# A change to a kernel

A Trainium2 kernel in raw Bass. Each change is traced through the code before it is run; then its result is given, and at the end why.

## The inputs

From the reference program:

~~~python
kernel_name = 'mk_conv_seq_d4_conv_nchw384_r2_b30434'
~~~

The reference program's inputs, by name, type and shape:

~~~text
x: float32 [2, 192, 112, 112]
L0_conv_qkv_w: float32 [192, 576]
L0_conv_proj_w: float32 [192, 192]
L0_conv_proj_b: float32 [192]
L0_conv_ln1_g: float32 [192]
L0_conv_ln1_b: float32 [192]
L0_conv_ln2_g: float32 [192]
L0_conv_ln2_b: float32 [192]
L0_conv_fc1_w: float32 [192, 768]
L0_conv_fc1_b: float32 [768]
L0_conv_fc2_w: float32 [768, 192]
L0_conv_fc2_b: float32 [192]
L1_conv_fusion_w: float32 [192, 384]
L1_conv_fusion_b: float32 [192]
L1_conv_ln_w: float32 [192]
L1_conv_ln_b: float32 [192]
L2_conv_dw_w: float32 [192, 1, 7, 7]
L2_conv_dw_b: float32 [192]
L2_conv_ln_w: float32 [192]
L2_conv_ln_b: float32 [192]
L2_conv_w1: float32 [192, 768]
L2_conv_b1: float32 [768]
L2_conv_grn_gamma: float32 [768]
L2_conv_grn_beta: float32 [768]
L2_conv_w2: float32 [768, 192]
L2_conv_b2: float32 [192]
L3_conv_w_lk: float32 [192, 1, 13, 13]
L3_conv_w_b0: float32 [192, 1, 5, 5]
L3_conv_w_b1: float32 [192, 1, 7, 7]
L3_conv_w_b2: float32 [192, 1, 7, 7]
L3_conv_w_b3: float32 [192, 1, 3, 3]
L3_conv_w_b4: float32 [192, 1, 3, 3]
L3_conv_w_b5: float32 [192, 1, 3, 3]
L3_conv_bn_gamma: float32 [7, 192]
L3_conv_bn_beta: float32 [7, 192]
L3_conv_bn_mean: float32 [7, 192]
L3_conv_bn_var: float32 [7, 192]
~~~

## The kernel

This version passes the check below. Parts that the changes do not touch are left out, as marked.

~~~python
import concourse.bass as bass
from concourse import mybir
from contextlib import ExitStack
F32 = mybir.dt.float32
ALU = mybir.AluOpType
ACT = mybir.ActivationFunctionType
AX = mybir.AxisListType
C = 192
KC = 2
CH = C // KC
HID = 4 * C
MC = HID // 128
IMG, BY, BX = 2, 14, 7
HW = 112
PER = BY * BX
NB = IMG * PER
NS = IMG * BY
NH, HD = 8, 24
ROW = HW * 8
KW = 13
GP = 40
GROWS = 32
GSZ = GROWS * GP
GRUN = 24 * GP
# ... lines 25 to 27 left out
WRAPC = 6
class Step:
    def __init__(self, g, j, unroll):
        self.g, self.j, self.unroll = g, j, unroll
    def back(self, lag):
        return Step(self.g, self.j - lag, self.unroll)
# ... lines 34 to 39 stand in the diff
    def reached(self, k):
        return not self.fixed or self.n >= k
    def inside(self, count):
        return not self.fixed or 0 <= self.n < count
    def buf(self, ring):
        return self.j % ring
    def turn(self, ring):
        return self.g * (self.unroll // ring) + self.j // ring
# ... lines 48 to 56 left out
def at_hand(eng, value):
    return value if isinstance(value, int) else eng.snap(eng.to_reg(value))
def view(ap, dims, shift=0):
    return bass.AP(ap.tensor, ap.offset + shift, [list(ap.ap[0])] + [list(d) for d in dims])
def at(ap, i):
    return ap[:, bass.ds(i, 1)].rearrange("p o c -> p (o c)")
class Scope:
    def __init__(self, nc, tag, stack):
        self.nc, self.tag, self.stack = nc, tag, stack
    def sb(self, name, shape):
        return self.stack.enter_context(self.nc.sbuf_tensor(f"{self.tag}_{name}", shape, F32))
# ... lines 68 to 71 left out
def prepare(nc, a, d, stack):
# ... lines 73 to 76 left out
    wt = [s.sb(f"taps{i}", [CH, KC, k, k]) for i, k in enumerate(side)]
    w7 = s.sb("taps7", [CH, KC, 7, 7])
    bn = s.sb("bn", [CH, 4, KC, 7])
    merged = s.sb("merged", [CH, KC, KW, KW])
    inv = s.sb("inv", [CH, KC, 7])
    half = s.sb("half", [CH, KC, 7])
    shift = s.sb("shift", [CH, KC, 7])
    bias = s.sb("bias", [CH, KC])
    zrow = s.sb("zrow", [CH, KC, HW])
    padded = [[s.sb(f"pad{i}{h}", [CH, KC, GSZ]) for h in range(2)] for i in range(2)]
    loaded, var_ok, inv_ok, zeroed, built, biased, stored, chain, cleared = (
        s.sem(x) for x in ("loaded", "var_ok", "inv_ok", "zeroed", "built", "biased", "stored", "chain", "cleared"))
    nload = len(taps) + 1 + 4
    with nc.Block() as block:
        @block.sync
        def _(sp):
            for t, name in zip(wt, taps):
                sp.dma_start(t[:, :, :, :], a["L3_conv_" + name].rearrange("(k p) o y x -> p k (o y) x", k=KC)).then_inc(loaded, 16)
            sp.dma_start(w7[:, :, :, :], a["L2_conv_dw_w"].rearrange("(k p) o y x -> p k (o y) x", k=KC)).then_inc(loaded, 16)
            for i, name in enumerate(("gamma", "beta", "mean", "var")):
                sp.dma_start(bn[:, i, :, :], a["L3_conv_bn_" + name].rearrange("(k p) j -> p k j", k=KC)).then_inc(loaded, 16)
# ... lines 98 to 109 left out
        def _(pool):
# ... lines 111 to 115 left out
            pool.wait_ge(loaded, 16 * nload)
            nc.gpsimd.tensor_scalar(bn[:, 3], bn[:, 3], 1e-5, None, ALU.add).then_inc(var_ok, 1)
# ... lines 118 to 121 left out
        def _(dve):
# ... lines 123 to 127 left out
            dve.wait_ge(loaded, 16 * nload)
            dve.wait_ge(inv_ok, 1)
            dve.wait_ge(cleared, 5)
            then(nc.vector.tensor_tensor(inv[:, :, :], inv[:, :, :], bn[:, 0], ALU.mult))
            then(nc.vector.tensor_tensor(shift[:, :, :], inv[:, :, :], bn[:, 2], ALU.mult))
            then(nc.vector.tensor_tensor(shift[:, :, :], bn[:, 1], shift[:, :, :], ALU.subtract))
            nc.vector.reduce_sum(bias[:, :], shift[:, :, :], AX.X).then_inc(biased, 1)
            for k in range(KC):
                then(nc.vector.tensor_scalar(merged[:, k], wt[0][:, k], inv[:, k, 0:1], None, ALU.mult))
                for j in range(1, 7):
                    lo, st = KW // 2 - side[j] // 2 * dilation[j], dilation[j]
                    sub = merged[:, k, lo:KW - lo:st, lo:KW - lo:st]
                    then(nc.vector.scalar_tensor_tensor(sub, wt[j][:, k], inv[:, k, j:j + 1], sub, ALU.mult, ALU.add))
            for i, (src, side_i) in enumerate(((w7, 7), (merged, KW))):
                off = (KW - side_i) // 2
                for h in range(2):
                    for k in range(KC):
                        rows = padded[i][h][:, k, :].rearrange("p (r g) -> p r g", g=GP)[:, GR0 + off:GR0 + off + side_i]
                        then(nc.vector.tensor_copy(rows[:, :, GC0[h] + off:GC0[h] + off + side_i], src[:, k]))
                        if h:
                            n = WRAPC - off
                            then(nc.vector.tensor_copy(rows[:, :, GWRAP + off:GWRAP + off + n], src[:, k, :, 0:n]))
            nc.vector.nop().then_inc(built, 1)
def attention(nc, a, d, X, PS, stack):
    s = Scope(nc, "att", stack)
    XR, XB = 4, 12
    wqk = s.sb("wqk", [CH, KC, 4, 4, 32])
    wv = s.sb("wv", [CH, KC, C])
    wp = s.sb("wp", [CH, KC, C])
    gb = s.sb("gb", [CH, 2, KC])
    pb = s.sb("pb", [128, C])
    ident = s.sb("ident", [128, 128])
    x = s.sb("x", [128, XR, C])
    st = s.sb("st", [128, 2, 6])
    mv = s.sb("mv", [128, 4, 2])
    ve = s.sb("ve", [128, 2])
    rs = s.sb("rs", [128, 4])
    mhalf = s.sb("mhalf", [128, 1])
    xn = s.sb("xn", [128, 2, C])
# ... lines 167 to 176 stand in the diff
    ot = s.sb("ot", [CH, 2, KC, 128])
# ... lines 178 to 195 stand in the diff
            nc.sync.dma_start(wv[:, :, :], a["L0_conv_qkv_w"].rearrange("(k p) n -> p k n", k=KC)[:, :, 2 * C:3 * C]).then_inc(wloaded, 16)
            nc.sync.dma_start(wp[:, :, :], a["L0_conv_proj_w"].rearrange("(k p) n -> p k n", k=KC)).then_inc(wloaded, 16)
            nc.sync.dma_start(gb[:, 0, :], a["L0_conv_ln1_g"].rearrange("(k p) -> p k", k=KC)).then_inc(wloaded, 16)
            nc.sync.dma_start(gb[:, 1, :], a["L0_conv_ln1_b"].rearrange("(k p) -> p k", k=KC)).then_inc(wloaded, 16)
            nc.sync.dma_start(pb[:, :], a["L0_conv_proj_b"].partition_broadcast(128)).then_inc(wloaded, 16)
            sp.wait_ge(ready, 1)
            for k in range(KC):
                for ch in range(4):
                    src = a["L0_conv_qkv_w"][k * CH:(k + 1) * CH, ch * CH:(ch + 1) * CH].rearrange("p (h e) -> p h e", e=HD)
                    nc.sync.dma_start(wqk[:, k, ch, :, 0:HD], src).then_inc(wloaded, 16)
            def body(t):
                if t.reached(XR):
                    sp.wait_ge(q["xn_ready"], t.n - XR + 1)
                    sp.wait_ge(q["xpb_ready"], t.n - XR + 1)
                sp.dma_start(x[:, t.buf(XR), :], d["x"][bass.ds(t.n, 1)].rearrange("o p c -> (o p) c")).then_inc(loaded[t.buf(XR)], 16)
            run_steps(sp, NB, U, HEAD, 0, body)
        @block.gpsimd
        def _(pool):
            nc.gpsimd.memset(wqk[:, :, :, :, :], 0.0).then_inc(ready, 1)
            nc.gpsimd.memset(mhalf[:, :], -0.5).then_inc(ready, 1)
            nc.gpsimd.memset(ident[:, :], 0.0).then_inc(ready, 1)
            nc.gpsimd.memset(vbd[:, :, :, :, :, :], 0.0).then_inc(ready, 1)
            pool.wait_ge(ready, 4)
            nc.gpsimd.affine_select(out=ident[:, :], in_=ident[:, :], compare_op=ALU.not_equal, fill=1.0, base=0,
                                    pattern=[[-1, 128]], channel_multiplier=1).then_inc(ready, 1)
            pool.wait_ge(wloaded, 16 * 13)
            def body(t):
                if t.inside(NB):
                    reached = at_hand(pool, t.n + 1)
                    pool.wait_ge(ready, READY)
                    pool.wait_ge(q["aggr"], reached)
                    nc.gpsimd.tensor_scalar(ve[:, t.buf(2):t.buf(2) + 1], mv[:, t.buf(4), 1:2], 1e-5, None, ALU.add).then_inc(q["var_ok"], 1)
                    pool.wait_ge(q["var_ok"], t.n + 1)
                    if t.reached(4):
                        pool.wait_ge(q["xn_ready"], t.n - 3)
                    nc.gpsimd.tensor_tensor(rs[:, t.buf(4):t.buf(4) + 1], ve[:, t.buf(2):t.buf(2) + 1], mhalf[:, :], ALU.pow).then_inc(q["rstd"], 1)
                    if t.reached(XB):
                        pool.wait_ge(q["resid"], t.n - XB + 1)
                    nc.gpsimd.tensor_tensor(xpb[:, t.buf(XB), :], x[:, t.buf(XR), :], pb[:, :], ALU.add).then_inc(q["xpb_ready"], 1)
            run_steps(pool, NB, U, HEAD, 0, body)
# ... lines 236 to 260 stand in the diff
                    s4 = psS.rearrange("p h (e m) -> p h e m", e=2)
                    nc.vector.reduce_max(mx[:, b.buf(2), :].rearrange("p (h e) -> p h e", e=2), s4, AX.X).then_inc(q["max"], 1)
                    dve.wait_ge(q["max"], b.n + 1)
                    if b.reached(2):
# ... lines 265 to 277 stand in the diff
                    nc.vector.reciprocal(ri[:, b.buf(2), :].rearrange("p (h e o) -> p h e o", e=2, o=1), o4[:, :, :, HD:HD + 1]).then_inc(q["recip"], 1)
                    dve.wait_ge(q["recip"], b.n + 1)
                    if b.reached(2):
# ... lines 281 to 291 stand in the diff
            act.wait_ge(wloaded, 16 * 13)
            act.wait_ge(ready, READY)
            def body(t):
                b = t.back(2)
                if b.inside(NB):
                    act.wait_ge(q["xt"], b.n + 1)
                    if b.reached(2):
                        act.wait_ge(q["v"], b.n - 1)
                    for k in range(KC):
# ... lines 301 to 306 stand in the diff
                    if b.reached(2):
# ... lines 308 to 326 stand in the diff
                        act.wait_ge(q["proj"], b.n - 1)
                    nc.scalar.activation(ot[:, b.buf(2), :, :], psOT.rearrange("p (k n) -> p k n", k=KC), ACT.Identity).then_inc(q["ot_ready"], 1)
            run_steps(act, NB, U, HEAD, LAG, body)
        @block.tensor
        def _(pe):
# ... lines 332 to 383 stand in the diff
                    if b.reached(1):
                        pe.wait_ge(q["qk_ready"], b.n)
                    for ch in range(4):
                        for k in range(KC):
# ... lines 388 to 393 stand in the diff
                        for k in range(KC):
# ... lines 395 to 408 stand in the diff
        self.nc, self.X, self.eps, self.hring = nc, X, eps, hring
        self.w1 = s.sb("w1", [CH, KC, HID])
        self.b1 = s.sb("b1", [128, MC])
        self.gb = s.sb("gb", [CH, 2, KC])
        self.ident = s.sb("ident", [128, 128])
        self.st = s.sb("st", [128, 2, 6])
        self.mv = s.sb("mv", [128, 2, 2])
        self.ve = s.sb("ve", [128, 2])
        self.rs = s.sb("rs", [128, 2])
        self.mhalf = s.sb("mhalf", [128, 1])
        self.xn = s.sb("xn", [128, 2, C])
        self.h = s.sb("h", [CH, 2, KC, 128])
        self.hid = s.sb("hid", [128, hring, MC, 128])
        self.psU = [PS[:, 2 * i:2 * i + 2, :].rearrange("p b n -> p (b n)") for i in range(2)]
        self.psT = PS[0:CH, 4, 0:256]
        self.q = {x: s.sem(x) for x in ("ready", "loaded", "stats", "aggr", "var_ok", "rstd", "xn_ready", "xt", "h_ready", "up", "hid_ready")}
    def load(self, eng, w, b, g, shift):
        for dst, src in ((self.w1[:, :, :], w.rearrange("(k p) n -> p k n", k=KC)), (self.b1[:, :], b.rearrange("(m p) -> p m", m=MC)),
                         (self.gb[:, 0, :], g.rearrange("(k p) -> p k", k=KC)), (self.gb[:, 1, :], shift.rearrange("(k p) -> p k", k=KC))):
            eng.dma_start(dst, src).then_inc(self.q["loaded"], 16)
    def constants(self, pool):
        self.nc.gpsimd.memset(self.mhalf[:, :], -0.5).then_inc(self.q["ready"], 1)
        self.nc.gpsimd.memset(self.ident[:, :], 0.0).then_inc(self.q["ready"], 1)
        pool.wait_ge(self.q["ready"], 2)
        self.nc.gpsimd.affine_select(out=self.ident[:, :], in_=self.ident[:, :], compare_op=ALU.not_equal, fill=1.0, base=0,
                                     pattern=[[-1, 128]], channel_multiplier=1).then_inc(self.q["ready"], 1)
    def wait_weights(self, eng):
        eng.wait_ge(self.q["loaded"], 16 * 4)
        eng.wait_ge(self.q["ready"], 3)
    def stats(self, dve, b):
        nc, q = self.nc, self.q
        nc.vector.bn_stats(out=self.st[:, b.buf(2), :], in_=at(self.X, b.n)).then_inc(q["stats"], 1)
        reached = at_hand(dve, b.n + 1)
        dve.wait_ge(q["ready"], 3)
        dve.wait_ge(q["stats"], reached)
        nc.vector.bn_aggr(out=self.mv[:, b.buf(2), :], in_=self.st[:, b.buf(2), :]).then_inc(q["aggr"], 1)
    def rstd(self, pool, b):
        nc, q = self.nc, self.q
        one = slice(b.buf(2), b.buf(2) + 1)
        reached = at_hand(pool, b.n + 1)
        pool.wait_ge(q["ready"], 3)
        pool.wait_ge(q["aggr"], reached)
        nc.gpsimd.tensor_scalar(self.ve[:, one], self.mv[:, b.buf(2), 1:2], self.eps, None, ALU.add).then_inc(q["var_ok"], 1)
        pool.wait_ge(q["var_ok"], b.n + 1)
        if b.reached(2):
            pool.wait_ge(q["xn_ready"], b.n - 1)
        nc.gpsimd.tensor_tensor(self.rs[:, one], self.ve[:, one], self.mhalf[:, :], ALU.pow).then_inc(q["rstd"], 1)
    def normalize(self, dve, b):
        nc, q = self.nc, self.q
        dve.wait_ge(q["rstd"], b.n + 1)
        if b.reached(2):
            dve.wait_ge(q["xt"], b.n - 1)
        nc.vector.tensor_scalar(self.xn[:, b.buf(2), :], at(self.X, b.n), self.mv[:, b.buf(2), 0:1], self.rs[:, b.buf(2):b.buf(2) + 1],
                                ALU.subtract, ALU.mult).then_inc(q["xn_ready"], 1)
    def transpose(self, pe, b):
        nc, q = self.nc, self.q
        pe.wait_ge(q["xn_ready"], b.n + 1)
        if b.reached(1):
            pe.wait_ge(q["h_ready"], b.n)
        for k in range(KC):
            last = nc.tensor.transpose(self.psT[:, k * 128:(k + 1) * 128], self.xn[:, b.buf(2), k * CH:(k + 1) * CH], self.ident[:, :])
        last.then_inc(q["xt"], 1)
    def gain(self, act, b):
        nc, q = self.nc, self.q
        act.wait_ge(q["xt"], b.n + 1)
        if b.reached(2):
            act.wait_ge(q["up"], b.n - 1)
        for k in range(KC):
            last = nc.scalar.activation(self.h[:, b.buf(2), k, :], self.psT[:, k * 128:(k + 1) * 128], ACT.Identity,
                                        bias=self.gb[:, 1, k:k + 1], scale=self.gb[:, 0, k:k + 1])
        last.then_inc(q["h_ready"], 1)
    def up(self, pe, b):
        nc, q = self.nc, self.q
        pe.wait_ge(q["h_ready"], b.n + 1)
# ... lines 483 to 496 left out
def mlp(nc, a, d, X, PS, stack):
    s = Scope(nc, "mlp", stack)
    n = NormUp(nc, s, X, PS, 1e-5, 2)
    w2 = s.sb("w2", [128, MC, C])
    b2 = s.sb("b2", [128, C])
    ab = s.sb("ab", [128, 2, C])
    x1 = s.sb("x1", [128, 2, C])
    strip = s.sb("strip", [CH, 2, KC, 8, HW])
    psD = [PS[:, 6 + i, 0:C] for i in range(2)]
# ... lines 506 to 512 stand in the diff
            n.load(sp, a["L0_conv_fc1_w"], a["L0_conv_fc1_b"], a["L0_conv_ln2_g"], a["L0_conv_ln2_b"])
            sp.dma_start(w2[:, :, :], a["L0_conv_fc2_w"].rearrange("(m p) n -> p m n", m=MC)).then_inc(q["w2loaded"], 16)
            sp.dma_start(b2[:, :], a["L0_conv_fc2_b"].partition_broadcast(128)).then_inc(q["w2loaded"], 16)
            for img in range(IMG):
                with sp.Fori(0, BY // 2) as g:
# ... lines 518 to 523 left out
                sp.wait_ge(stored[j], 16 * (NS // 2))
        @block.gpsimd
        def _(pool):
            n.constants(pool)
            pool.wait_ge(q["w2loaded"], 32)
            def body(t):
# ... lines 530 to 541 stand in the diff
                    pool.wait_ge(q["x1_ready"], reached)
                    nc.gpsimd.tensor_copy(at(X, b.n), x1[:, b.buf(2), :]).then_inc(q["kept"], 1)
            run_steps(pool, NB, U, HEAD, LAG, body)
        @block.vector
        def _(dve):
            def body(t):
                b = t.back(1)
                if b.inside(NB):
# ... lines 550 to 556 stand in the diff
                    if b.reached(2):
                        dve.wait_ge(q["x1t"], b.n - 1)
                        dve.wait_ge(q["kept"], b.n - 1)
                    nc.vector.tensor_tensor(x1[:, b.buf(2), :], psD[b.buf(2)], ab[:, b.buf(2), :], ALU.add).then_inc(q["x1_ready"], 1)
            run_steps(dve, NB, U, HEAD, LAG, body)
        @block.scalar
# ... lines 563 to 569 stand in the diff
                        act.wait_ge(stored[b.buf(2 * BX) // BX], b.turn(2 * BX) * 16)
                    for k in range(KC):
                        dst = strip[:, b.buf(2 * BX) // BX, k, :, b.buf(BX) * 16:b.buf(BX) * 16 + 16].rearrange("p r (w c) -> p w r c", w=2)
                        last = nc.scalar.activation(dst, psT1[:, k * 128:(k + 1) * 128].rearrange("p (w r c) -> p w r c", w=2, r=8), ACT.Identity)
                    last.then_inc(q["strip_ready"], 1)
                b = t.back(2)
                if b.inside(NB):
                    n.gain(act, b)
                b = t.back(3)
                if b.inside(NB):
                    if b.reached(2):
                        act.wait_ge(q["down"], b.n - 1)
                    n.gelu(act, b, [[1, 128]], [[1, 128]])
            run_steps(act, NB, U, HEAD, LAG, body)
        @block.tensor
        def _(pe):
# ... lines 586 to 592 stand in the diff
                        pe.wait_ge(q["strip_ready"], b.n)
                    for k in range(KC):
                        last = nc.tensor.transpose(psT1[:, k * 128:(k + 1) * 128], x1[:, b.buf(2), k * CH:(k + 1) * CH], n.ident[:, :])
                    last.then_inc(q["x1t"], 1)
# ... lines 597 to 603 stand in the diff
                        pe.wait_ge(q["x1_ready"], b.n - 1)
                    for m in range(MC):
                        last = nc.tensor.matmul(psD[b.buf(2)], n.hid[:, b.buf(2), m, :], w2[:, m, :], start=(m == 0), stop=(m == MC - 1))
                    last.then_inc(q["down"], 1)
                b = t.back(3)
                if b.inside(NB):
                    n.up(pe, b)
            run_steps(pe, NB, U, HEAD, LAG, body)
def sobel(nc, a, d, X, PS, stack):
    s = Scope(nc, "sobel", stack)
    wf = s.sb("wf", [CH, 2 * KC, C])
    row = s.sb("row", [128, 3, C])
    xin = s.sb("xin", [CH, KC, 10, HW + 2])
    dx = s.sb("dx", [CH, 10, HW])
    sx = s.sb("sx", [CH, 8, HW])
    sm = s.sb("sm", [CH, 2, 10, HW])
    edge = s.sb("edge", [CH, 2 * KC, BX, 128])
    f = s.sb("f", [128, BX, C])
    st = s.sb("st", [128, BX, 6])
    mv = s.sb("mv", [128, BX, 2])
    ve = s.sb("ve", [128, BX])
    rs = s.sb("rs", [128, BX])
    mhalf = s.sb("mhalf", [128, BX])
    loaded = s.sems("loaded", KC)
    q = {x: s.sem(x) for x in ("wloaded", "ready", "dx", "sm1", "sm2", "sx1", "sx2", "sy", "fused", "f", "stats", "aggr", "var_ok",
                               "rstd", "scaled", "normed", "gelu", "added", "stored")}
    U, HEAD, LAG = 2, 2, 1
    def psF(t, j):
        return PS[:, 4 * t.buf(2) + j // 2, j % 2 * 256:j % 2 * 256 + C]
# ... lines 633 to 636 left out
    with nc.Block() as block:
        @block.sync
        def _(sp):
            sp.dma_start(wf[:, :, :], a["L1_conv_fusion_wT"].rearrange("(k p) n -> p k n", p=CH)).then_inc(q["wloaded"], 16)
            for i, name in enumerate(("fusion_b", "ln_w", "ln_b")):
                sp.dma_start(row[:, i, :], a["L1_conv_" + name].partition_broadcast(128)).then_inc(q["wloaded"], 16)
            sp.wait_ge(q["ready"], 2)
            def load(t, img, r):
                for k in range(KC):
# ... lines 646 to 648 left out
                    sp.dma_start(xin[:, k, :, 1:HW + 1], d["x1"][img, k * CH:(k + 1) * CH, r, :]).then_inc(loaded[k], 16)
            def store(t):
                sp.wait_ge(q["added"], t.n + 1)
                sp.dma_start(d["x2"][bass.ds(t.n * BX, BX)].rearrange("b p c -> p b c"), X[:, bass.ds(t.n * BX, BX), :]).then_inc(q["stored"], 16)
            for img in range(IMG):
                for j in range(2):
                    t = Step(0, img * BY + j, 1)
                    load(t, img, slice(8 * j, 8 * j + 10))
                    if t.reached(2):
                        store(t.back(2))
# ... lines 659 to 665 left out
        def _(pool):
            nc.gpsimd.memset(xin[:, :, :, 0:HW + 2:HW + 1], 0.0).then_inc(q["ready"], 1)
            nc.gpsimd.memset(mhalf[:, :], -0.5).then_inc(q["ready"], 1)
            pool.wait_ge(q["ready"], 2)
            def body(t):
                if t.inside(NS):
                    for k in range(KC):
# ... lines 673 to 675 left out
                        nc.gpsimd.tensor_tensor(sm[:, one], sm[:, one], xin[:, k, :, 2:HW + 2], ALU.add).then_inc(q["sm2"], 1)
# ... lines 677 to 679 left out
                        nc.gpsimd.tensor_tensor(in_blocks(KC + k), rows8(sm[:, one, 2:10, :]), rows8(sm[:, one, 0:8, :]), ALU.subtract).then_inc(q["sy"], 1)
                b = t.back(1)
                if b.inside(NS):
                    reached = at_hand(pool, b.n * BX + BX)
                    pool.wait_ge(q["ready"], 2)
                    pool.wait_ge(q["aggr"], reached)
                    nc.gpsimd.tensor_scalar(ve[:, :], mv[:, :, 1], 1e-5, None, ALU.add).then_inc(q["var_ok"], 1)
                    pool.wait_ge(q["var_ok"], b.n + 1)
                    nc.gpsimd.tensor_tensor(rs[:, :], ve[:, :], mhalf[:, :], ALU.pow).then_inc(q["rstd"], 1)
                    pool.wait_ge(q["gelu"], b.n + 1)
                    strip = X[:, bass.ds(b.n * BX, BX), :]
                    nc.gpsimd.tensor_tensor(strip, strip, f[:, :, :], ALU.add).then_inc(q["added"], 1)
            run_steps(pool, NS, U, HEAD, LAG, body)
        @block.vector
        def _(dve):
            dve.wait_ge(q["ready"], 2)
            dve.wait_ge(q["wloaded"], 64)
            def body(t):
                if t.inside(NS):
                    for k in range(KC):
                        b = t.n * KC + k
                        one = (t.j * KC + k) % 2
                        dve.wait_ge(loaded[k], t.n * 16 + 16)
                        if t.reached(1):
                            dve.wait_ge(q["sy"], b - 1)
                        nc.vector.scalar_tensor_tensor(sm[:, one], xin[:, k, :, 1:HW + 1], 2.0, xin[:, k, :, 0:HW], ALU.mult, ALU.add).then_inc(q["sm1"], 1)
                        if t.reached(1) or k:
                            dve.wait_ge(q["sx2"], b)
                        nc.vector.tensor_tensor(dx[:, :, :], xin[:, k, :, 2:HW + 2], xin[:, k, :, 0:HW], ALU.subtract).then_inc(q["dx"], 1)
                        dve.wait_ge(q["dx"], b + 1)
                        nc.vector.scalar_tensor_tensor(sx[:, :, :], dx[:, 1:9, :], 2.0, dx[:, 0:8, :], ALU.mult, ALU.add).then_inc(q["sx1"], 1)
# ... lines 711 to 713 left out
                        nc.vector.tensor_tensor(in_blocks(k), rows8(sx[:, :, :]), rows8(dx[:, 2:10, :]), ALU.add).then_inc(q["sx2"], 1)
                b = t.back(1)
                if b.inside(NS):
                    if b.reached(1):
                        dve.wait_ge(q["added"], b.n)
                    for j in range(BX):
                        if j % 2 == 0:
                            dve.wait_ge(q["fused"], b.n * BX + min(j + 2, BX))
                        nc.vector.tensor_tensor(f[:, j, :], psF(b, j), row[:, 0, :], ALU.add).then_inc(q["f"], 1)
                    for j in range(BX):
                        dve.wait_ge(q["f"], b.n * BX + j + 1)
                        nc.vector.bn_stats(out=st[:, j, :], in_=f[:, j, :]).then_inc(q["stats"], 1)
                    for j in range(BX):
                        reached = at_hand(dve, b.n * BX + j + 1)
                        dve.wait_ge(q["ready"], 2)
                        dve.wait_ge(q["stats"], reached)
                        nc.vector.bn_aggr(out=mv[:, j, :], in_=st[:, j, :]).then_inc(q["aggr"], 1)
                    for j in range(BX):
                        if j == 0:
                            dve.wait_ge(q["aggr"], b.n * BX + BX)
                        nc.vector.scalar_tensor_tensor(f[:, j, :], f[:, j, :], mv[:, j, 0:1], row[:, 1, :], ALU.subtract, ALU.mult).then_inc(q["scaled"], 1)
                    dve.wait_ge(q["rstd"], b.n + 1)
                    for j in range(BX):
                        dve.wait_ge(q["scaled"], b.n * BX + j + 1)
                        nc.vector.scalar_tensor_tensor(f[:, j, :], f[:, j, :], rs[:, j:j + 1], row[:, 2, :], ALU.mult, ALU.add).then_inc(q["normed"], 1)
            run_steps(dve, NS, U, HEAD, LAG, body)
        @block.scalar
        def _(act):
# ... lines 742 to 744 left out
            run_steps(act, NS, U, HEAD, 0, body)
        @block.tensor
        def _(pe):
# ... lines 748 to 757 left out
            run_steps(pe, NS, U, HEAD, 0, body)
def depthwise(nc, tag, taps, bias, X, PS, out, stack):
    s = Scope(nc, tag, stack)
    U, HEAD, LAG, R = 4, 8, 2, 2
# ... lines 762 to 767 left out
    loaded = s.sems("loaded", U)
    q = {x: s.sem(x) for x in ("bloaded", "ready", "mats_a", "mats_b", "xc_ready", "xs_half", "xs_ready", "conv", "result")}
    stored = s.sems("stored", 2)
    def ps(b):
        return PS[:, b.buf(4), 0:NB].rearrange("p (i y x) -> p i y x", i=IMG, y=BY)
    def toeplitz(b, shifted):
        return view(raw[:, b.buf(U), 0:1], [[-GP, 24], [-1, 16]], 23 * GP + 15 + 16 * shifted)
    with nc.Block() as block:
        @block.sync
        def _(sp):
            sp.dma_start(brow[:, :], bias.partition_broadcast(128)).then_inc(q["bloaded"], 16)
            def body(t):
# ... lines 780 to 783 left out
                for h in range(2):
                    src = bass.AP(taps.tensor, taps.offset + h * C * GSZ + b.n * GSZ, [[GP, 8], [1, 8], [1, GRUN]])
                    sp.dma_start(raw[64 * h:64 * h + 64, b.buf(U), :], src).then_inc(loaded[b.buf(U)], 16)
            run_steps(sp, C, U, HEAD, 0, body)
        @block.gpsimd
        def _(pool):
            nc.gpsimd.memset(xs[:, :, :, :], 0.0).then_inc(q["ready"], 1)
            pool.wait_ge(q["ready"], 1)
            def body(t):
                b = t
                reached = at_hand(pool, b.n - R + 1)
                pool.wait_ge(q["ready"], 1)
                if b.reached(R):
                    pool.wait_ge(q["conv"], reached)
                for h in range(2):
                    if h:
                        pool.wait_ge(q["xs_half"], b.n + 1)
                    src = X[64 * h:64 * h + 64, :, bass.ds(b.n, 1)].rearrange("p (y x) o -> p y (x o)", x=BX)
# ... lines 802 to 808 left out
        def _(dve):
            def body(t):
# ... lines 811 to 815 left out
                dve.wait_ge(loaded[b.buf(U)], b.turn(U) * 32 + 32)
# ... lines 817 to 819 left out
        def _(act):
            act.wait_ge(q["bloaded"], 16)
            def body(t):
                b = t
                if b.inside(C):
                    if b.reached(R):
                        act.wait_ge(q["conv"], b.n - R + 1)
                    act.wait_ge(loaded[b.buf(U)], b.turn(U) * 32 + 32)
                    nc.scalar.activation(mats[:, b.buf(R), 1], toeplitz(b, 1), ACT.Identity).then_inc(q["mats_b"], 1)
                b = t.back(2)
                if b.inside(C):
                    act.wait_ge(q["conv"], b.n + 1)
                    src = PS[:, b.buf(4), 0:NB]
                    if out is None:
                        dst = X[:, :, bass.ds(b.n, 1)].rearrange("p b o -> p (b o)")
                    else:
                        dst = res[:, b.buf(2 * U) // U, b.buf(U), :]
                        if b.reached(2 * U) and b.buf(U) == 0:
                            act.wait_ge(stored[b.buf(2 * U) // U], b.turn(2 * U) * 16)
                    nc.scalar.activation(dst, src, ACT.Identity, bias=brow[:, bass.ds(b.n, 1)]).then_inc(q["result"], 1)
# ... lines 840 to 847 left out
        def _(pe):
            def body(t):
# ... lines 850 to 856 left out
                src = (xc[:, b.buf(R)], xs[:, b.buf(R)].rearrange("p (i y) x -> p i y x", i=IMG))
# ... lines 858 to 863 left out
def hidden(nc, a, d, X, PS, gain2, cvec, stack):
# ... lines 865 to 871 left out
    U, HEAD, LAG = 4, 8, 4
    with nc.Block() as block:
# ... lines 874 to 883 left out
        def _(pool):
            n.constants(pool)
            def body(t):
# ... lines 887 to 889 left out
                if b.inside(NB):
# ... lines 891 to 894 left out
                    nc.gpsimd.tensor_tensor(sq[:, b.buf(2)], hb, hb, ALU.mult).then_inc(q["sq"], 1)
            run_steps(pool, NB, U, HEAD, LAG, body)
        @block.vector
        def _(dve):
            def body(t):
# ... lines 900 to 905 left out
                if b.inside(NB):
                    dve.wait_ge(q["sq"], b.n + 1)
                    nc.vector.reduce_sum(at(ss, b.n), sq[:, b.buf(2)], AX.X).then_inc(q["ss"], 1)
            run_steps(dve, NB, U, HEAD, LAG, body)
        @block.scalar
        def _(act):
            n.wait_weights(act)
            def body(t):
# ... lines 914 to 917 left out
                if b.inside(NB):
                    if b.reached(HR):
                        act.wait_ge(stored[b.buf(HR)], b.turn(HR) * 16)
# ... lines 921 to 943 left out
    scale = s.sb("scale", [128, IMG, MC])
    psM = PS[:, 0, 0:IMG * MC]
    psC = PS[:, 1, 0:C]
    g = {x: s.sem("grn_" + x) for x in ("loaded", "ready", "tot", "gx", "sums", "chain", "beta", "const")}
    with nc.Block() as block:
        @block.sync
        def _(sp):
            sp.dma_start(w2[:, :, :], a["L2_conv_w2"].rearrange("(m p) n -> p m n", m=MC)).then_inc(g["loaded"], 16)
            sp.dma_start(gbv[:, 0, :], a["L2_conv_grn_gamma"].rearrange("(m p) -> p m", m=MC)).then_inc(g["loaded"], 16)
            sp.dma_start(gbv[:, 1, :], a["L2_conv_grn_beta"].rearrange("(m p) -> p m", m=MC)).then_inc(g["loaded"], 16)
            sp.dma_start(b2[:, :], a["L2_conv_b2"].partition_broadcast(128)).then_inc(g["loaded"], 16)
        @block.gpsimd
        def _(pool):
            nc.gpsimd.memset(ones[:, :], 1.0).then_inc(g["ready"], 1)
            nc.gpsimd.memset(phalf[:, :, :], 0.5).then_inc(g["ready"], 1)
            pool.wait_ge(g["ready"], 2)
# ... lines 960 to 962 left out
        def _(pe):
            pe.wait_ge(g["gx"], 1)
            nc.tensor.matmul(psM, ones[:, :], gx[:, :, :].rearrange("p i m -> p (i m)"), start=True, stop=True).then_inc(g["sums"], 1)
            pe.wait_ge(g["loaded"], 64)
# ... lines 967 to 971 left out
        def _(dve):
# ... lines 973 to 977 left out
            nc.vector.reduce_sum(tot[:, :, :], ss[:, :, :].rearrange("p (i n) m -> p i m n", i=IMG), AX.X).then_inc(g["tot"], 1)
            dve.wait_ge(g["loaded"], 64)
# ... lines 980 to 992 left out
def project(nc, a, d, X, PS, gain2, cvec, stack):
    s = Scope(nc, "down", stack)
    R = BX
# ... lines 996 to 998 left out
    q = {x: s.sem(x) for x in ("resid", "down", "out")}
    with nc.Block() as block:
# ... lines 1001 to 1011 left out
        def _(pool):
            def body(b):
                pool.wait_ge(xloaded[b.buf(R)], b.turn(R) * 16 + 16)
                nc.gpsimd.tensor_tensor(x2[:, b.buf(R), :], x2[:, b.buf(R), :], cvec[:, :], ALU.add).then_inc(q["resid"], 1)
            run_steps(pool, NB, R, R, 0, body)
        @block.vector
        def _(dve):
            def body(b):
                dve.wait_ge(q["resid"], b.n + 1)
                dve.wait_ge(q["down"], b.n + 1)
                nc.vector.tensor_tensor(at(X, b.n), PS[:, b.buf(R), 0:C], x2[:, b.buf(R), :], ALU.add).then_inc(q["out"], 1)
            run_steps(dve, NB, R, R, 0, body)
        @block.tensor
        def _(pe):
            for img in range(IMG):
                def body(b):
                    b = Step(b.g, b.j + img * PER, R)
                    pe.wait_ge(hloaded[b.buf(R)], b.turn(R) * 16 + 16)
# ... lines 1030 to 1035 left out
def build(nc, a, out):
# ... lines 1037 to 1040 left out
    d["taps"] = nc.dram_tensor("scratch_taps", [2, 2, C, GSZ], F32, kind="Internal").ap()
# ... lines 1042 to 1045 left out
    with ExitStack() as whole:
        whole.enter_context(nc.allow_non_contiguous_dma(reason="vectors of 192 to 768 elements, once"))
        X = whole.enter_context(nc.sbuf_tensor("X", [128, NB, C], F32))
        PS = whole.enter_context(nc.psum_tensor("PS", [128, 8, 512], F32))
# ... lines 1050 to 1088 left out
~~~

## The check

Each version is built for the chip and then run in the instruction-level simulator with its race detector on. The run must end, and the outputs must be finite and agree with the reference within bounds. A version can fail by a data race, a semaphore race, a deadlock, NaN or inf, wrong values, a read of memory that it has not written, or a refusal by the build. The simulator fills memory that was never written with NaN and refuses most reads of bytes that still belong to an earlier tile.

## Change 1, to the kernel above

~~~diff
--- before.py
+++ after.py
@@ -34,6 +34,8 @@
     @property
     def n(self):
         return self.g * self.unroll + self.j
+    def upto(self, k):
+        return min(self.n + k, NB) if self.fixed else self.n + k
     @property
     def fixed(self):
         return isinstance(self.g, int)
@@ -167,10 +169,10 @@
     xpb = s.sb("xpb", [128, XB, C])
     h = s.sb("h", [CH, 2, KC, 2, 2, 64])
     qk = s.sb("qk", [128, 2, 4, 128])
-    vbd = s.sb("vbd", [128, 4, 2, 4, 2, HD + 1])
+    vbd = s.sb("vbd", [128, 6, 2, 4, 2, HD + 1])
     mx = s.sb("mx", [128, 2, NH])
     sd = s.sb("sd", [128, 2, 512])
-    p = s.sb("p", [128, 2, 512])
+    p = s.sb("p", [128, 4, 512])
     pt = s.sb("pt", [128, 2, 4, 128])
     ri = s.sb("ri", [128, 2, NH])
     o = s.sb("o", [128, 2, C])
@@ -178,18 +180,18 @@
     psS = PS[:, 0:4, 0:128]
     psPV = PS[:, 0, 128:328]
     psPJ = PS[:, 1, 128:128 + C]
-    psT = PS[0:CH, 4, 0:256]
-    psOT = PS[0:CH, 5, 0:256]
-    psQK = PS[:, 6, :]
-    psV = PS[:, 7, 0:2 * C]
-    psPT = PS[:, 2:4, 128:384]
+    psT = PS[0:CH, 7, 0:256]
+    psOT = PS[0:CH, 7, 256:512]
+    psQK = PS[:, 5, :]
+    psV = PS[:, 6, 0:2 * C]
+    psPT = PS[:, 4, :]
     wloaded, ready, loaded = s.sem("wloaded"), s.sem("ready"), s.sems("loaded", XR)
     names = ("stats", "aggr", "var_ok", "rstd", "xn_ready", "xt", "h_ready", "qk", "qk_ready", "v", "v_ready",
              "scores", "max", "shifted", "probs", "pt", "pt_ready", "pv", "recip", "o_ready", "ot", "ot_ready",
              "proj", "resid", "xpb_ready")
     q = {x: s.sem(x) for x in names}
-    READY = 5 + 4 * 2
-    HEAD, LAG, U = 16, 8, 12
+    READY = 5 + 6 * 2
+    HEAD, LAG, U = 16, 9, 12
     with nc.Block() as block:
         @block.sync
         def _(sp):
@@ -236,25 +238,10 @@
         @block.vector
         def _(dve):
             dve.wait_ge(ready, 5)
-            for b in range(4):
+            for b in range(6):
                 for e in range(2):
                     nc.vector.memset(vbd[64 * e:64 * e + 64, b, :, :, e, HD:HD + 1], 1.0).then_inc(ready, 1)
             def body(t):
-                b = t
-                if b.inside(NB):
-                    dve.wait_ge(loaded[b.buf(XR)], 16 * (b.turn(XR) + 1))
-                    nc.vector.bn_stats(out=st[:, b.buf(2), :], in_=x[:, b.buf(XR), :]).then_inc(q["stats"], 1)
-                    reached = at_hand(dve, b.n + 1)
-                    dve.wait_ge(ready, READY)
-                    dve.wait_ge(q["stats"], reached)
-                    nc.vector.bn_aggr(out=mv[:, b.buf(4), :], in_=st[:, b.buf(2), :]).then_inc(q["aggr"], 1)
-                b = t.back(1)
-                if b.inside(NB):
-                    dve.wait_ge(q["rstd"], b.n + 1)
-                    if b.reached(2):
-                        dve.wait_ge(q["xt"], b.n - 1)
-                    nc.vector.tensor_scalar(xn[:, b.buf(2), :], x[:, b.buf(XR), :], mv[:, b.buf(4), 0:1], rs[:, b.buf(4):b.buf(4) + 1],
-                                            ALU.subtract, ALU.mult).then_inc(q["xn_ready"], 1)
                 b = t.back(4)
                 if b.inside(NB):
                     dve.wait_ge(q["scores"], b.n + 1)
@@ -265,13 +252,12 @@
                         dve.wait_ge(q["probs"], b.n - 1)
                     nc.vector.tensor_tensor(sd[:, b.buf(2), :].rearrange("p (h e m) -> p h e m", h=4, e=2), s4,
                                             view(mx[:, b.buf(2), :], [[2, 4], [1, 2], [0, 64]]), ALU.subtract).then_inc(q["shifted"], 1)
-                b = t.back(5)
-                if b.inside(NB):
-                    dve.wait_ge(q["pt"], b.n + 1)
-                    if b.reached(2):
-                        dve.wait_ge(q["pv"], b.n - 1)
-                    nc.vector.tensor_copy(pt[:, b.buf(2), :, :].rearrange("p (a b) n -> p a (b n)", a=2), psPT).then_inc(q["pt_ready"], 1)
-                b = t.back(6)
+                b = t.back(9)
+                if b.inside(NB):
+                    dve.wait_ge(q["proj"], b.n + 1)
+                    dve.wait_ge(q["xpb_ready"], b.n + 1)
+                    nc.vector.tensor_tensor(at(X, b.n), psPJ, xpb[:, b.buf(XB), :], ALU.add).then_inc(q["resid"], 1)
+                b = t.back(7)
                 if b.inside(NB):
                     dve.wait_ge(q["pv"], b.n + 1)
                     o4 = psPV.rearrange("p (h e c) -> p h e c", h=4, e=2)
@@ -281,11 +267,27 @@
                         dve.wait_ge(q["ot"], b.n - 1)
                     nc.vector.tensor_tensor(o[:, b.buf(2), :].rearrange("p (e h c) -> p h e c", h=4, e=2), o4[:, :, :, 0:HD],
                                             view(ri[:, b.buf(2), :], [[2, 4], [1, 2], [0, HD]]), ALU.mult).then_inc(q["o_ready"], 1)
-                b = t.back(8)
-                if b.inside(NB):
-                    dve.wait_ge(q["proj"], b.n + 1)
-                    dve.wait_ge(q["xpb_ready"], b.n + 1)
-                    nc.vector.tensor_tensor(at(X, b.n), psPJ, xpb[:, b.buf(XB), :], ALU.add).then_inc(q["resid"], 1)
+                b = t.back(6)
+                if b.inside(NB):
+                    dve.wait_ge(q["pt"], b.n + 1)
+                    if b.reached(2):
+                        dve.wait_ge(q["pv"], b.n - 1)
+                    nc.vector.tensor_copy(pt[:, b.buf(2), :, :].rearrange("p h n -> p (h n)"), psPT).then_inc(q["pt_ready"], 1)
+                b = t.back(1)
+                if b.inside(NB):
+                    dve.wait_ge(q["rstd"], b.n + 1)
+                    if b.reached(2):
+                        dve.wait_ge(q["xt"], b.n - 1)
+                    nc.vector.tensor_scalar(xn[:, b.buf(2), :], x[:, b.buf(XR), :], mv[:, b.buf(4), 0:1], rs[:, b.buf(4):b.buf(4) + 1],
+                                            ALU.subtract, ALU.mult).then_inc(q["xn_ready"], 1)
+                b = t
+                if b.inside(NB):
+                    dve.wait_ge(loaded[b.buf(XR)], 16 * (b.turn(XR) + 1))
+                    nc.vector.bn_stats(out=st[:, b.buf(2), :], in_=x[:, b.buf(XR), :]).then_inc(q["stats"], 1)
+                    reached = at_hand(dve, b.n + 1)
+                    dve.wait_ge(ready, READY)
+                    dve.wait_ge(q["stats"], reached)
+                    nc.vector.bn_aggr(out=mv[:, b.buf(4), :], in_=st[:, b.buf(2), :]).then_inc(q["aggr"], 1)
             run_steps(dve, NB, U, HEAD, LAG, body)
         @block.scalar
         def _(act):
@@ -301,6 +303,12 @@
                         last = nc.scalar.activation(h[:, b.buf(2), k, :, :, :], view(psT[:, k * 128:k * 128 + 1], [[64, 2], [0, 2], [1, 64]]),
                                                     ACT.Identity, bias=gb[:, 1, k:k + 1], scale=gb[:, 0, k:k + 1])
                     last.then_inc(q["h_ready"], 1)
+                b = t.back(4)
+                if b.inside(NB):
+                    act.wait_ge(q["shifted"], b.n + 1)
+                    if b.reached(4):
+                        act.wait_ge(q["pt"], b.n - 3)
+                    nc.scalar.activation(p[:, b.buf(4), :], sd[:, b.buf(2), :], ACT.Exp, scale=float(HD) ** -0.5).then_inc(q["probs"], 1)
                 b = t.back(3)
                 if b.inside(NB):
                     act.wait_ge(q["qk"], b.n + 1)
@@ -308,19 +316,13 @@
                         act.wait_ge(q["scores"], b.n - 1)
                     nc.scalar.activation(qk[:, b.buf(2), :, :], psQK.rearrange("p (c n) -> p c n", c=4), ACT.Identity).then_inc(q["qk_ready"], 1)
                     act.wait_ge(q["v"], b.n + 1)
-                    if b.reached(4):
-                        act.wait_ge(q["pv"], b.n - 3)
+                    if b.reached(6):
+                        act.wait_ge(q["pv"], b.n - 5)
                     for e in range(2):
                         src = psV[64 * e:64 * e + 64, :].rearrange("p (w e h c) -> p w e h c", w=2, e=2, h=4)[:, :, e]
-                        last = nc.scalar.activation(vbd[64 * e:64 * e + 64, b.buf(4), :, :, e, 0:HD], src, ACT.Identity)
+                        last = nc.scalar.activation(vbd[64 * e:64 * e + 64, b.buf(6), :, :, e, 0:HD], src, ACT.Identity)
                     last.then_inc(q["v_ready"], 1)
-                b = t.back(4)
-                if b.inside(NB):
-                    act.wait_ge(q["shifted"], b.n + 1)
-                    if b.reached(2):
-                        act.wait_ge(q["pt"], b.n - 1)
-                    nc.scalar.activation(p[:, b.buf(2), :], sd[:, b.buf(2), :], ACT.Exp, scale=float(HD) ** -0.5).then_inc(q["probs"], 1)
-                b = t.back(7)
+                b = t.back(8)
                 if b.inside(NB):
                     act.wait_ge(q["ot"], b.n + 1)
                     if b.reached(2):
@@ -332,52 +334,31 @@
             pe.wait_ge(wloaded, 16 * 13)
             pe.wait_ge(ready, READY)
             def body(t):
-                b = t.back(8)
-                if b.inside(NB):
-                    pe.wait_ge(q["ot_ready"], b.n + 1)
-                    if b.reached(1):
-                        pe.wait_ge(q["resid"], b.n)
-                    for k in range(KC):
-                        last = nc.tensor.matmul(psPJ, ot[:, b.buf(2), k, :], wp[:, k, :], start=(k == 0), stop=(k == KC - 1))
-                    last.then_inc(q["proj"], 1)
-                b = t.back(7)
-                if b.inside(NB):
-                    pe.wait_ge(q["o_ready"], b.n + 1)
-                    if b.reached(1):
-                        pe.wait_ge(q["ot_ready"], b.n)
-                    for k in range(KC):
-                        last = nc.tensor.transpose(psOT[:, k * 128:(k + 1) * 128], o[:, b.buf(2), k * CH:(k + 1) * CH], ident[:, :])
-                    last.then_inc(q["ot"], 1)
-                b = t.back(6)
-                if b.inside(NB):
-                    pe.wait_ge(q["pt_ready"], b.n + 1)
-                    pe.wait_ge(q["v_ready"], b.n + 1)
-                    if b.reached(1):
-                        pe.wait_ge(q["o_ready"], b.n)
-                    for w in range(2):
-                        for hp in range(4):
-                            last = nc.tensor.matmul(psPV[64 * w:64 * w + 64, hp * 50:hp * 50 + 50], pt[:, b.buf(2), hp, 64 * w:64 * w + 64],
-                                                    vbd[:, b.buf(4), w, hp, :, :].rearrange("p e c -> p (e c)"), start=True, stop=True)
-                    last.then_inc(q["pv"], 1)
-                b = t.back(5)
-                if b.inside(NB):
-                    pe.wait_ge(q["probs"], b.n + 1)
-                    if b.reached(1):
-                        pe.wait_ge(q["pt_ready"], b.n)
-                    for hp in range(4):
-                        last = nc.tensor.transpose(psPT[:, hp // 2, hp % 2 * 128:hp % 2 * 128 + 128], p[:, b.buf(2), hp * 128:hp * 128 + 128], ident[:, :])
-                    last.then_inc(q["pt"], 1)
                 b = t.back(4)
                 if b.inside(NB):
                     pe.wait_ge(q["qk_ready"], b.n + 1)
                     if b.reached(1):
                         pe.wait_ge(q["shifted"], b.n)
+                    if b.reached(6):
+                        pe.wait_ge(q["resid"], b.n - 5)
+                    if b.reached(4):
+                        pe.wait_ge(q["o_ready"], b.n - 3)
                     for e in range(2):
                         for w in range(2):
                             for hh in range(4):
                                 rows = qk[32 * hh:32 * hh + HD, b.buf(2), :, 64 * w:64 * w + 64]
                                 last = nc.tensor.matmul(psS[64 * w:64 * w + 64, hh, 64 * e:64 * e + 64], rows[:, e, :], rows[:, 2 + e, :], start=True, stop=True)
                     last.then_inc(q["scores"], 1)
+                b = t.back(2)
+                if b.inside(NB):
+                    pe.wait_ge(q["xn_ready"], b.n + 1)
+                    if b.reached(1):
+                        pe.wait_ge(q["h_ready"], b.n)
+                    if b.reached(7):
+                        pe.wait_ge(q["ot_ready"], b.n - 6)
+                    for k in range(KC):
+                        last = nc.tensor.transpose(psT[:, k * 128:(k + 1) * 128], xn[:, b.buf(2), k * CH:(k + 1) * CH], ident[:, :])
+                    last.then_inc(q["xt"], 1)
                 b = t.back(3)
                 if b.inside(NB):
                     pe.wait_ge(q["h_ready"], b.n + 1)
@@ -388,6 +369,29 @@
                             last = nc.tensor.matmul(psQK[:, ch * 128:(ch + 1) * 128], wqk[:, k, ch, :, :].rearrange("p h e -> p (h e)"),
                                                     h[:, b.buf(2), k, :, 0, :], start=(k == 0), stop=(k == KC - 1))
                     last.then_inc(q["qk"], 1)
+                b = t.back(9)
+                if b.inside(NB):
+                    pe.wait_ge(q["ot_ready"], b.n + 1)
+                    if b.reached(1):
+                        pe.wait_ge(q["resid"], b.n)
+                    pe.wait_ge(q["shifted"], b.upto(6))
+                    for k in range(KC):
+                        last = nc.tensor.matmul(psPJ, ot[:, b.buf(2), k, :], wp[:, k, :], start=(k == 0), stop=(k == KC - 1))
+                    last.then_inc(q["proj"], 1)
+                b = t.back(7)
+                if b.inside(NB):
+                    pe.wait_ge(q["pt_ready"], b.n + 1)
+                    pe.wait_ge(q["v_ready"], b.n + 1)
+                    if b.reached(1):
+                        pe.wait_ge(q["o_ready"], b.n)
+                    pe.wait_ge(q["shifted"], b.upto(4))
+                    for w in range(2):
+                        for hp in range(4):
+                            last = nc.tensor.matmul(psPV[64 * w:64 * w + 64, hp * 50:hp * 50 + 50], pt[:, b.buf(2), hp, 64 * w:64 * w + 64],
+                                                    vbd[:, b.buf(6), w, hp, :, :].rearrange("p e c -> p (e c)"), start=True, stop=True)
+                    last.then_inc(q["pv"], 1)
+                b = t.back(3)
+                if b.inside(NB):
                     if b.reached(1):
                         pe.wait_ge(q["v_ready"], b.n)
                     for w in range(2):
@@ -395,14 +399,23 @@
                             last = nc.tensor.matmul(psV[:, w * C:(w + 1) * C], h[:, b.buf(2), k, w, :, :].rearrange("p e n -> p (e n)"),
                                                     wv[:, k, :], start=(k == 0), stop=(k == KC - 1))
                     last.then_inc(q["v"], 1)
-                b = t.back(2)
-                if b.inside(NB):
-                    pe.wait_ge(q["xn_ready"], b.n + 1)
+                b = t.back(8)
+                if b.inside(NB):
+                    pe.wait_ge(q["o_ready"], b.n + 1)
                     if b.reached(1):
-                        pe.wait_ge(q["h_ready"], b.n)
+                        pe.wait_ge(q["ot_ready"], b.n)
+                    pe.wait_ge(q["h_ready"], b.upto(7))
                     for k in range(KC):
-                        last = nc.tensor.transpose(psT[:, k * 128:(k + 1) * 128], xn[:, b.buf(2), k * CH:(k + 1) * CH], ident[:, :])
-                    last.then_inc(q["xt"], 1)
+                        last = nc.tensor.transpose(psOT[:, k * 128:(k + 1) * 128], o[:, b.buf(2), k * CH:(k + 1) * CH], ident[:, :])
+                    last.then_inc(q["ot"], 1)
+                b = t.back(6)
+                if b.inside(NB):
+                    pe.wait_ge(q["probs"], b.n + 1)
+                    if b.reached(1):
+                        pe.wait_ge(q["pt_ready"], b.n)
+                    for hp in range(4):
+                        last = nc.tensor.transpose(psPT[:, hp * 128:hp * 128 + 128], p[:, b.buf(4), hp * 128:hp * 128 + 128], ident[:, :])
+                    last.then_inc(q["pt"], 1)
             run_steps(pe, NB, U, HEAD, LAG, body)
 class NormUp:
     def __init__(self, nc, s, X, PS, eps, hring):
@@ -506,7 +519,7 @@
     psT1 = PS[0:CH, 5, 0:256]
     q = {x: s.sem(x) for x in ("w2loaded", "ab_ready", "down", "x1_ready", "kept", "x1t", "strip_ready")}
     stored = s.sems("stored", 2)
-    U, HEAD, LAG = 14, 14, 5
+    U, HEAD, LAG = 14, 14, 6
     with nc.Block() as block:
         @block.sync
         def _(sp):
@@ -530,12 +543,12 @@
                 b = t
                 if b.inside(NB):
                     n.rstd(pool, b)
-                b = t.back(3)
+                b = t.back(4)
                 if b.inside(NB):
                     if b.reached(2):
                         pool.wait_ge(q["x1_ready"], b.n - 1)
                     nc.gpsimd.tensor_tensor(ab[:, b.buf(2), :], at(X, b.n), b2[:, :], ALU.add).then_inc(q["ab_ready"], 1)
-                b = t.back(5)
+                b = t.back(6)
                 if b.inside(NB):
                     reached = at_hand(pool, b.n + 1)
                     pool.wait_ge(q["w2loaded"], 32)
@@ -550,7 +563,7 @@
                     n.normalize(dve, b)
                 if t.inside(NB):
                     n.stats(dve, t)
-                b = t.back(4)
+                b = t.back(5)
                 if b.inside(NB):
                     dve.wait_ge(q["down"], b.n + 1)
                     dve.wait_ge(q["ab_ready"], b.n + 1)
@@ -563,7 +576,7 @@
         def _(act):
             n.wait_weights(act)
             def body(t):
-                b = t.back(5)
+                b = t.back(6)
                 if b.inside(NB):
                     act.wait_ge(q["x1t"], b.n + 1)
                     if b.reached(2 * BX) and b.buf(BX) == 0:
@@ -586,7 +599,7 @@
             n.wait_weights(pe)
             pe.wait_ge(q["w2loaded"], 32)
             def body(t):
-                b = t.back(5)
+                b = t.back(6)
                 if b.inside(NB):
                     pe.wait_ge(q["x1_ready"], b.n + 1)
                     if b.reached(1):
@@ -597,7 +610,7 @@
                 b = t.back(2)
                 if b.inside(NB):
                     n.transpose(pe, b)
-                b = t.back(4)
+                b = t.back(5)
                 if b.inside(NB):
                     pe.wait_ge(n.q["hid_ready"], b.n + 1)
                     if b.reached(2):
~~~

### Trace

1. The hunks in order.
- `upto(k)` is new: n+k, clamped to NB in fixed steps.
- `vbd` goes from 4 slots to 6, and `p` from 2 to 4.
- PSUM: `psT` and `psOT` share bank 7, `psQK` is bank 5, `psV` bank 6, `psPT` bank 4. `psS` stays in banks 0-3, `psPV` in bank 0, `psPJ` in bank 1.
- READY becomes 17 and LAG 9. The vbd memset loop runs over 6.
- DVE order becomes shift(t-4), resid(t-9), pv read(t-7), pt copy(t-6), normalize(t-1), stats(t).
- ACT: h(t-2), exp(t-4), qk and v(t-3), ot(t-8).
- PE: scores(t-4), xt(t-2), QK(t-3), PJ(t-9), PV(t-7), V(t-3), OT(t-8), PT(t-6), with new waits.
- mlp: LAG 6; ab at lag 4, down and add at 5, x1t, strip and kept at 6.

2. Space. Attention in bytes per partition: wqk 4096, wv 1536, wp 1536, pb 768, ident 512, x 3072, xn 1536, xpb 9216, h 4096, qk 4096, vbd 6·2·4·2·25·4 = 9600, sd 4096, p 8192, pt 4096, o 1536, ot 2048. These make 60032. The small ones (gb 16, st 48, mv 32, ve 8, rs 16, mhalf 4, mx 64, ri 64) add 252. X is 196·768 = 150528. The sum is 210812 against about 208 KiB, the usable figure the Trainium skill gives for SBUF. It fits by about 2,000 bytes, which covers padding of the small tensors. Whether anything else is alive during attention lies in lines 1050-1088, which are left out.

3. Rings and trips. 12 is divisible by 6, 4 and 2, so slot numbers agree across loop turns. HEAD 16 plus 15·12 gives 196. `run_steps` is left out; taking HEAD as the unrolled steps, the first looped t is 16, where back(9) is 7, and the strictest of the new `reached` calls hold: xt has n = 14 ≥ 7, scores 12 ≥ 6, and the v write 13 ≥ 6. Does `upto` ask too much in the loop, where it is unclamped? At t=195: PJ has n=186 and asks 192, PV 188 asks 192, OT 187 asks 194. All are at most 196. In the tail the clamp gives 196, which is reached.

4. Banks 0 and 1, shared by PE writes and DVE reads. The hazard is DVE still reading `psPV` or `psPJ` when scores overwrites the bank beside it.
- scores(t-4) follows PV(t-8) and PJ(t-10) on PE. Its wait `o_ready >= b.n-3` is t-7, which covers block t-8. Its wait `resid >= b.n-5` is t-9, which covers block t-10.
- First trips: at t=8, b=4, PV(0) was issued at t=7 and `o_ready >= 1` is asked. At t=10, b=6, PJ(0) was issued at t=9 and `resid >= 1` is asked. At t=9, b=5, no PJ has yet been issued.
- Other direction: PJ(t-9) waits `shifted >= b.upto(6)` = t-3, so DVE has finished reading scores(t-4). PV(t-7) waits `upto(4)` = t-3, the same. At t=9 PJ(0) asks 6, which is block 5, the block just scored. Tail t=204: PJ(195) asks 196.
- The Trainium skill's PSUM page makes a bank × quadrant collision an error even at disjoint columns; all four pairs are ordered. PV against PJ are different banks.

5. Bank 7, PE writes against ACT reads of `psT` and `psOT`. xt(t-2) follows OT(t-9); `ot_ready >= b.n-6` = t-8 covers block t-9, and `reached(7)` starts at t=9 exactly after OT(0) at t=8. OT(t-8) follows xt(t-2); `h_ready >= b.upto(7)` = t-1 covers block t-2. At t=8 that is 7, block 6. Each also keeps its own predecessor wait (`h_ready >= b.n`, `ot_ready >= b.n`). No accumulation is open in that bank, so a start flag there clears nothing needed.

6. Banks 4, 5, 6. PT waits `pt_ready >= b.n`, QK waits `qk_ready >= b.n`, V waits `v_ready >= b.n`; one reader engine each. `psPT` is 512 fp32, exactly one bank, and the copy `"p h n -> p (h n)"` matches its shape. `psV` takes 384 columns.

   Could an accumulation be cut by another start flag? PJ's two k matmuls are adjacent on PE and so are each QK pair; the V lines show one psum target per w, with the loop line unaltered. Scores use row tiles hh in distinct banks hh, and nothing new shares banks 2 and 3.

7. SBUF reuse.
- p: exp(b) waits `pt >= b-3`, block b-4, for ring 4; PT reads `p[:, b.buf(4)]`.
- vbd: the write waits `pv >= b-5`, block b-6, for ring 6; PV reads `buf(6)`.
- sd: `probs >= b-1` covers b-2.
- pt: `pv >= b-1` covers b-2.
- o and ot: `ot >= b-1` and `proj >= b-1`.
- h: `v >= b-1` covers V(b-2), and QK(b-2) precedes that V on PE, where matmuls complete in order.
- xpb ring 12: the pool waits `resid >= n-11`; resid at lag 9 gives t-9, so t-12 is long past.
- vbd initial bytes: pool's memset covers the whole enlarged tensor, DVE waits 5, writes 12 ones columns, and 5+12 = 17 = READY, awaited by ACT and PE.

8. The moved stats. normalize(t-1) now precedes bn_stats(t). It waits `rstd >= t`, produced by pool step t-1 from aggr(t-1), issued last in DVE step t-1. At t=0 normalize is outside. x(t-1) was awaited as loaded by stats(t-1). bn_aggr(t) overwrites mv slot t-4: pool's read of it precedes rstd(t-1), already awaited, and normalize(t-4), earlier on DVE, is covered by the wait on `stats` before bn_aggr.

9. Deadlock, one middle step t, everything from t-1 done.
- PE scores(t-4) needs qk_ready(t-4), shifted(t-5), resid(t-10), o_ready(t-8): all t-1. Then xt and QK need xn(t-2), h(t-3): t-1.
- DVE shift(t-4) needs scores(t-4) and probs(t-6): proceeds. PJ and PV then proceed, since pt_ready(t-7) is DVE step t-1 and v_ready(t-7) is older.
- DVE resid and pv read follow. V follows on PE.
- ACT h(t-2) needs xt(t-2) and v(t-4): proceeds, which frees OT. ACT exp needs shift(t-4) and pt(t-8); qk needs QK(t-3); v needs V(t-3); ot(t-8) needs OT. PT(t-6) needs probs(t-6) from ACT step t-2.
- DVE pt copy waits PT, then normalize and stats. Does PT depend on that tail of DVE? No. The step closes without a cycle.

10. mlp. PE order: x1t(t-6), transpose(t-2), down(t-5), up(t-3). ACT's gelu(t-3) waits `down >= b-1`, block t-5, now issued in the same step, but before up(t-3). down(t-5) needs hid_ready(t-5), ACT step t-2, and x1_ready(t-7). add(t-5) needs ab_ready(t-5) from pool step t-1, x1t(t-7) and kept(t-7), both t-1. ab(t-4) needs x1_ready(t-6), DVE step t-1. x1t(t-6) needs x1_ready(t-6) and strip_ready(t-7). No cycle.

   Strip reuse: in the first looped step b.n runs from 8 to 21, and `b.buf(BX) == 0` holds at n=14 and n=21, with turn 1 and 16 awaited on the two halves. j=-7 would have been trouble under LAG 7, but LAG is 6. 196-14 = 182 = 13·14. `up`'s own waits are in part left out, and not altered.

11. Weighing. Every new bank sharing has waits in both directions whose counts match the block lags at the first trips, in the loop and in the tail. Rings, READY and the step order agree. The riskiest new access is `psOT` beside `psT` in bank 7; it is closed by `pe.wait_ge(q["h_ready"], b.upto(7))` and `pe.wait_ge(q["ot_ready"], b.n - 6)`. What remains is the space margin of about 2 KiB over unseen allocations. The forecast is a pass.

Verdict before the run: it passes the check (chance of passing: 88 in 100).

### Result

The version passed the check.

## Why change 1 passed

A near version failed with a data race:

~~~text
PsumBankConflict: PSUM bank conflict (core 0): PE WRITE(PS) and the earlier DVE READ(PS) both use PSUM bank 0, partitions 0-31, and nothing orders them: the earlier instruction is DVE instruction #73 and engine PE is only synchronized with DVE instructions through #71.
Prior Instruction I-738 : DVE TensorTensor wait:S[att_recip]>=1 out=[dt.float32@att_o_set:[[384, 128], [24, 4], [96, 2], [1, 24]]] in=[dt.float32@PS_set+128:[[4096, 128], [25, 8], [1, 24]], dt.float32@att_ri_set:[[16, 128], [1, 8], [0, 24]]] op=AluOpType.mult  update:S[att_o_ready]++1
[cut]
~~~

From that version to this one:

~~~diff
--- before.py
+++ after.py
@@ -342,4 +342,5 @@
                     if b.reached(6):
                         pe.wait_ge(q["resid"], b.n - 5)
+                    if b.reached(4):
                         pe.wait_ge(q["o_ready"], b.n - 3)
                     for e in range(2):
~~~

Scores and PV share PSUM bank 0: `psS = PS[:, 0:4, 0:128]` and `psPV = PS[:, 0, 128:328]`. Scores(b) on PE must not start until DVE has finished reading PV(b-4), issued one step before. The line is `pe.wait_ge(q["o_ready"], b.n - 3)` under `if b.reached(4):`. PV(0) is issued at t=7. At t=8 scores has b=4, and the wait asks for 1, the end of the multiply for block 0.

The near version lacked its own guard, so that wait fell under `if b.reached(6):`. Blocks 4 and 5 then went without it; from 6 on it was there. Block 4 was left with `pe.wait_ge(q["shifted"], b.n)`, that is 4, met by the subtraction of block 3. After that DVE still issues the reciprocal and the multiply. The message agrees: the reader is the `att_ri_set` multiply at `PS_set+128`, DVE #73, while PE knows DVE only through #71. The PE write is likely scores(4) against the multiply of block 0; the printed part of the message names only the reader's instruction.

Different columns do not help. The PSUM page counts a collision by bank and quadrant, and the message applies the same rule. In the other direction `b.upto(4)` holds PV until the score reads are done.

On a chip. No chip run of this version is shown, and a pass in the simulator leaves that open.

The trace in hindsight. The forecast was right. Step 4 decided it: its trip "At t=8, b=4, PV(0) was issued at t=7 and `o_ready >= 1` is asked" is the very wait the near version lacked.

Step 10 has one false aside: "j=-7 would have been trouble under LAG 7". With n = 7 the wait there asks for 0 and is met at once.

The space total recounts to 210812, with about 2,000 bytes left. The pass settles the doubt over unseen allocations. Step 3 assumed how `run_steps` uses HEAD, and step 2 left open what else is allocated; both rested on left-out lines. Step 11 ranked bank 7 as riskiest, while the near run broke in bank 0, which step 4 had closed.

To carry over. When a reordered pipeline lets two stages share a PSUM bank, check for each such wait the first block at which its own guard turns on: it must be no later than the first block that follows a use of the bank by the other stage, unless another wait already covers that use.
